# A change to a kernel

A Trainium2 kernel in raw Bass. Each change is traced through the code before it is run; then its result is given, and at the end why.

## The inputs

From the reference program:

~~~python
kernel_name = 'mk_recurrent_d1_jaxref_r8_5a8500'
~~~

The reference program's inputs, by name, type and shape:

~~~text
L0_attn_x: float32 [16, 512, 128]
L0_attn_time_maa_k: float32 [128]
L0_attn_time_maa_v: float32 [128]
L0_attn_time_maa_r: float32 [128]
L0_attn_time_decay: float32 [16]
L0_attn_time_faaaa: float32 [16]
L0_attn_Wr: float32 [128, 128]
L0_attn_br: float32 [128]
L0_attn_Wk: float32 [128, 128]
L0_attn_bk: float32 [128]
L0_attn_Wv: float32 [128, 128]
L0_attn_bv: float32 [128]
L0_attn_Wo: float32 [128, 128]
L0_attn_bo: float32 [128]
L0_ffn_gate_W: float32 [8, 128]
L0_ffn_w1_e: float32 [8, 128, 512]
L0_ffn_w3_e: float32 [8, 128, 512]
L0_ffn_w2_e: float32 [8, 512, 128]
L0_ffn_w1_s: float32 [8, 128, 64]
L0_ffn_w3_s: float32 [8, 128, 64]
L0_ffn_w2_s: float32 [8, 64, 128]
~~~

## The kernel

This version passes the check below. Parts that the changes do not touch are left out, as marked.

~~~python
from contextlib import ExitStack
import numpy as np
import concourse.bass as bass
from concourse import mybir
F32, F16, I32 = mybir.dt.float32, mybir.dt.float16, mybir.dt.int32
ALU = mybir.AluOpType
ACT = mybir.ActivationFunctionType
AX = mybir.AxisListType.X
P = 128
HEADS, HD = 16, 8
Q = 32
CH = P // Q
HPG = Q // HD
SEQ = 512
TPS = SEQ // P
EXPERTS, WIDTH = 8, 512
FC = WIDTH // P
EW = 3 * WIDTH
UNIT = 256
XS = SEQ + 2
SW = 2.0 ** 8
SA = 2.0 ** 8
SS = 2.0 ** 4
SY = 2.0 ** 6
CONST = {}
# ... lines 26 to 52 left out
def build(nc, nb, x, decay, per_head, maa, wT, bias, bias_rows, gateT, w1e, w3e, w2e, w1s, w3s, w2s, const, out):
    NTOK = nb * SEQ
    NT = NTOK // P
    SHARED = NTOK // UNIT
    ROUTED = 2 * NTOK // UNIT + EXPERTS - 1
    NU = SHARED + ROUTED
    NG = nb // 4
    NA = TPS * NG
    TPU = UNIT // P
    NTHR = NTOK // UNIT
    rows_in = nc.dram_tensor("sorted_rows", (ROUTED * UNIT, P), F32, kind="Internal").ap()
    rows_out = nc.dram_tensor("sorted_results", (ROUTED * UNIT, P), F32, kind="Internal").ap()
    ctx = ExitStack()
    with ctx:
        def sb(name, shape, dt=F32):
            return ctx.enter_context(nc.sbuf_tensor(name, shape, dt))
        def carve(*regions):
            left = [[r, 0] for r in regions]
            def take(shape, dt=F32):
                n = int(np.prod(shape[1:]))
                words = n if dt != F16 else n // 2
                for r in left:
                    if r[1] + words <= r[0].shape[1]:
                        v = r[0][:, r[1]:r[1] + words]
                        r[1] += words
                        break
                else:
                    raise ValueError("no room")
                if dt != F32:
                    v = v.bitcast(dt)
                names = "abc"[:len(shape) - 1]
                if len(names) > 1:
                    v = v.rearrange(f"p ({' '.join(names)}) -> p {' '.join(names)}", **dict(zip(names, shape[1:])))
                return v
            return take
        sems, waited = {}, {}
        def sem(name):
            if name not in sems:
                sems[name] = ctx.enter_context(nc.semaphore(name))
            return sems[name]
        def done(instruction, name, n=1):
            instruction.then_inc(sem(name), n)
        def wait(eng, name, n):
            key = (str(eng.engine), name)
            if n > waited.get(key, 0):
                waited[key] = n
                eng.wait_ge(sem(name), n)
        cst = sb("cst", [P, const.shape[1]])
        def C(name):
            at, n = CONST[name]
            return cst[:, at:at + n]
# ... lines 104 to 110 left out
        ffn = sb("ffn", [P, NT, P])
        before = sb("before", [P, P], F16)
# ... lines 113 to 121 left out
        psum = [ctx.enter_context(nc.psum_tensor(f"bank{i}", [P, 512], F32)) for i in range(8)]
        NXB = 3
# ... lines 124 to 127 left out
        take = carve(hidden[:, :])
# ... lines 129 to 132 left out
        NYB = 3
        ybuf = sb("ybuf", [P, NYB, TPU, P])
        take = carve(ffn[:, NT // 2:, :].rearrange("p a b -> p (a b)"))
        lg = take([P, NT, EXPERTS])
        ta = take([P, NT, EXPERTS])
# ... lines 138 to 142 left out
        zsum = sb("zsum", [P, NT])
        gates = [sb(f"gates{k}", [P, NT]) for k in range(2)]
        incl = take([P, EXPERTS, NT])
        posn = take([P, NT, EXPERTS])
# ... lines 147 to 162 left out
        wtmp = early([P, HEADS, Q])
        wk = sb("wk", [P, P])
        wb0 = early([P, Q])
        wb = sb("wb", [P, Q])
# ... lines 167 to 173 left out
        brk = sb("brk", [P, 2])
        brs = sb("brs", [P, 2])
        brm = sb("brm", [P, HPG])
        bro = early([P, 3 * P])
        brh = early([P, 3 * P], F16)
        brl = early([P, 3 * P], F16)
        brw = sb("brw", [P, 3 * P], F16)
        f2 = sb("f2", [P, P], F16)
        f2y = sb("f2y", [P, P], F16)
        slot16 = sb("slot16", [P, HPG])
        take = carve(wwords[:, :], hidden[:, :], rows[:, :, :].rearrange("p a b -> p (a b)"),
                     stage[:, :, :].rearrange("p a b -> p (a b)"))
        rh = take([P, 2, 512], F16)
        rl = take([P, 2, 512], F16)
        rm = take([P, 2, HPG, 512])
        k32 = take([P, 2, 512])
        kt = take([P, 2, 2, P])
        kth = take([P, 2, 4, P], F16)
        ktl = take([P, 2, 4, P], F16)
        vh = take([P, 2, 4, P], F16)
        vl = take([P, 2, 4, P], F16)
        v32 = take([P, 2, 4, P])
        a32 = take([P, 2, 512])
        NUM = 3
        um = take([P, NUM, 512])
# ... lines 199 to 205 left out
        yl = take([P, 2, 512], F16)
        picked = [take([P, 2, 4, P]) for k in range(2)]
        xin = take([P, 2, 4, P])
        mo = take([P, 2, 4, P])
        gt = take([P, 2, 512])
        res = take([P, 2, 512])
# ... lines 212 to 214 left out
        block = ctx.enter_context(nc.Block())
        pe, act, dve, pool, sp = {}, {}, {}, {}, {}
        V, A, T, G = nc.vector, nc.scalar, nc.tensor, nc.gpsimd
        def rep(ap, n):
            return ap.unsqueeze(2).to_broadcast([ap.shape[0], ap.shape[1], n])
        def rep_mid(ap, n):
            return ap.unsqueeze(1).to_broadcast([ap.shape[0], n, ap.shape[1]])
        def sp_start():
            for b in range(nb):
                done(nc.sync.dma_start(rows[:, b * TPS:(b + 1) * TPS, :], x_rows[b]), f"x_in{b}", 16)
                if b == 0:
                    done(nc.sync.dma_start(cst[:, :], const), "const_in", 16)
                    done(nc.sync.dma_start(gate32[:, :], gateT), "gate_in", 16)
                    for dst, src in ((dec, decay), (hdc, per_head), (mx, maa), (w32, wT), (brk, bias)):
                        done(nc.sync.dma_start(dst[:], src), "small_in", 16)
        def expert_of(k):
            return (k - 1) % (EXPERTS + 1)
        def sp_weights(k):
            s, e = k % 2, expert_of(k)
            if k >= 2:
                wait(nc.sync, "w_lo", k - 1)
            w1, w3, w2 = (w1s, w3s, w2s) if e == EXPERTS else (w1e[e], w3e[e], w2e[e])
            for i, w in enumerate((w1, w3, w2)):
                dst = stage[:, s, i * WIDTH:(i + 1) * WIDTH]
                if e == EXPERTS and i < 2:
                    w = w.rearrange("n d f -> d n f")
                    dst = dst.rearrange("p (n f) -> p n f", n=8)
# ... lines 242 to 245 left out
        def sp_zero():
            wait(nc.sync, "zeros", 1)
            n = ROUTED * UNIT
            z = zero_rows
            flat = rows_in.rearrange("(p a) d -> p (a d)", p=P)
            width, at = flat.shape[1], 0
            while at < width:
                k = min(z.shape[1], width - at)
                done(nc.sync.dma_start(flat[:, at:at + k], z[:, 0:k]), "zeroed", 16)
                at += k
# ... lines 256 to 260 left out
            done(V.tensor_copy(before[:, :], C("before")), "tri")
# ... lines 262 to 268 left out
        def pool_prologue():
            for t in (xh, xl):
                for b in range(nb):
                    done(G.memset(t[:, b * XS:b * XS + 2], 0.0), "zero_cols")
        def dve_stats(b):
            wait(V, f"x_in{b}", 16)
            for t in range(b * TPS, (b + 1) * TPS):
                done(V.bn_stats(stats[:, t, :], rows[:, t, :]), "bn")
            wait(V, "bn", (b + 1) * TPS)
            for t in range(b * TPS, (b + 1) * TPS):
                done(V.bn_aggr(mv[:, t, :], stats[:, t, :]), "mv")
            wait(V, "mv", (b + 1) * TPS)
            done(V.tensor_scalar(vare[:, b * TPS:(b + 1) * TPS], mv[:, b * TPS:(b + 1) * TPS, 1], 1e-5, None,
                                 ALU.add), "vare")
        def act_std(b):
            wait(A, "vare", b + 1)
            done(A.activation(std[:, b * TPS:(b + 1) * TPS], vare[:, b * TPS:(b + 1) * TPS], ACT.Sqrt), "std")
        def dve_norm(b):
            wait(V, "std", b + 1)
            done(V.reciprocal(rstd[:, b * TPS:(b + 1) * TPS], std[:, b * TPS:(b + 1) * TPS]), "rstd")
            wait(V, "rstd", b + 1)
            for t in range(b * TPS, (b + 1) * TPS):
                done(V.tensor_scalar(rows[:, t, :], rows[:, t, :], mv[:, t, 0:1], rstd[:, t:t + 1],
                                     ALU.subtract, ALU.mult), "normed")
        def pe_flip(b):
            wait(T, "const_in", 16)
            wait(T, "normed", (b + 1) * TPS)
            if b >= 4:
                wait(T, "x_lo", b - 3)
            for t in range(TPS):
                i = T.transpose(psum[b % 4][:, t * P:(t + 1) * P], rows[:, b * TPS + t, :], C("ident"))
            done(i, "flipped")
        def act_flip(b):
            wait(A, "flipped", b + 1)
            done(A.copy(xh[:, b * XS + 2:(b + 1) * XS], psum[b % 4][:, :]), "x_hi")
        def dve_flip(b):
            wait(V, "x_hi", b + 1)
            done(V.tensor_tensor(xl[:, b * XS + 2:(b + 1) * XS], psum[b % 4][:, :], xh[:, b * XS + 2:(b + 1) * XS],
                                 ALU.subtract), "x_lo")
        def pe_gate(b):
            wait(T, "gate_s", 3)
            wait(T, "x_lo", b + 1)
            for t in range(TPS):
                at = b * XS + 2 + t * P
                o = psum[7][:, (b * TPS + t) * EXPERTS:(b * TPS + t + 1) * EXPERTS]
                T.matmul(o, xh[:, at:at + P], gateh[:, :], start=True, stop=False)
                T.matmul(o, xh[:, at:at + P], gatel[:, :], start=False, stop=False)
                i = T.matmul(o, xl[:, at:at + P], gateh[:, :], start=False, stop=True)
            done(i, "logits")
        def act_split_w(k):
            s, e = k % 2, expert_of(k)
            wait(A, "w_scaled", k + 1)
            done(A.copy(wh[:, e * EW:(e + 1) * EW], stage[:, s, :]), "w_hi")
        def pool_split_w(k):
            s, e = k % 2, expert_of(k)
            wait(G, f"w_in{s}", 48 * (k // 2 + 1))
            done(G.tensor_scalar(stage[:, s, :], stage[:, s, :], SW, None, ALU.mult), "w_scaled")
            wait(G, "w_scaled", k + 1)
            wait(G, "w_hi", k + 1)
            done(G.tensor_tensor(wl[:, e * EW:(e + 1) * EW], stage[:, s, :], wh[:, e * EW:(e + 1) * EW],
                                 ALU.subtract), "w_lo")
        def dve_route():
            n = [0]
            def link(i):
                n[0] += 1
                done(i, "route")
                wait(V, "route", n[0])
# ... lines 336 to 383 left out
            done(V.tensor_scalar(gates[0][:, :], zsum[:, :], 0.5, None, ALU.mult), "gates")
            wait(V, "gates", 1)
            done(V.tensor_tensor(gates[1][:, :], tc_[:, :], gates[0][:, :], ALU.mult), "gates")
        def act_route():
            wait(A, "shifted", 2)
            done(A.activation(ta[:, :, :], ta[:, :, :], ACT.Exp, scale=1.0 / SW), "exps")
            done(A.activation(tc_[:, :], tc_[:, :], ACT.Exp, scale=1.0 / SW), "exps")
        ROUTE_CHOSEN = 1 + 5 * 2 + 1 + 1
        def pe_route():
            wait(T, "tri", 2)
            wait(T, "route", ROUTE_CHOSEN)
            m = chosen[:, :, :].rearrange("p t e -> p (t e)")
            T.matmul(psum[0][:, 0:NT * EXPERTS], before[:, :], m, start=True, stop=True)
            done(T.matmul(psum[1][:, 0:NT * EXPERTS], ones16[:, :], m, start=True, stop=True), "counts")
        def pool_scatter():
            wait(G, "places", 2)
            wait(G, "normed", NT)
            wait(G, "zeroed", 16 * zero_dmas)
            for t in range(NT):
                for k in range(2):
                    done(G.indirect_dma_start(rows_in, bass.IndirectOffsetOnAxis(pos[k][:, t:t + 1], 0),
                                              rows[:, t, :], None), "scattered", 16)
        def routed(v):
            return v >= SHARED
        def sp_sorted(v):
            r = v - SHARED
            wait(nc.sync, "scattered", 16 * 2 * NT)
            if r >= NXB:
                wait(nc.sync, "s_flipped", r - NXB + 1)
            done(nc.sync.dma_start(srows[:, r % NXB, :, :],
                                   rows_in[r * UNIT:(r + 1) * UNIT, :].rearrange("(t p) d -> p t d", p=P)),
                 f"s_in{r % NXB}", 16)
        def pe_sorted(v):
            r = v - SHARED
            wait(T, f"s_in{r % NXB}", 16 * (r // NXB + 1))
            if r == 0:
                wait(T, "route", ROUTE_CHOSEN)
            if r >= 2:
                wait(T, "s_lo", r - 1)
            for t in range(TPU):
                i = T.transpose(psum[6 + r % 2][:, t * P:(t + 1) * P], srows[:, r % NXB, t, :], C("ident"))
            done(i, "s_flipped")
        def act_sorted(v):
            r = v - SHARED
            wait(A, "s_flipped", r + 1)
            if r >= NXB:
                wait(A, "up", 2 * (v - NXB + 1))
            done(A.copy(sxh[:, r % NXB, :], psum[6 + r % 2][:, 0:UNIT]), "s_hi")
        def dve_sorted(v):
            r = v - SHARED
            wait(V, "s_hi", r + 1)
            done(V.tensor_tensor(sxl[:, r % NXB, :], psum[6 + r % 2][:, 0:UNIT], sxh[:, r % NXB, :],
                                 ALU.subtract), "s_lo")
        expert_at = {}
        def weights(v, part, c):
            at = part * WIDTH + c * P
            if not routed(v):
                at += EXPERTS * EW
                return wh[:, at:at + P], wl[:, at:at + P]
            d = bass.ds(expert_at[v] + at, P)
            return wh[:, d], wl[:, d]
# ... lines 445 to 471 left out
        def act_up(v, h):
            i = 2 * v + h
            wait(A, "up", i + 1)
            if i == 0:
                wait(A, "aconst_ready", 1)
            if i >= 2:
                wait(A, "gated", i - 1)
            done(A.activation(sg[:, i % 2, :], psum[2 * (i % 2)][:, :], ACT.Silu, scale=1.0 / SW), "silu")
        def dve_up(v, h):
            i = 2 * v + h
            wait(V, "silu", i + 1)
            if i >= 2:
                wait(V, "gu_lo", i - 1)
            done(V.tensor_tensor(gu[:, i % 2, :], sg[:, i % 2, :], psum[2 * (i % 2) + 1][:, :], ALU.mult), "gated")
        def act_split(v, h):
            i = 2 * v + h
            wait(A, "gated", i + 1)
            if v >= 2:
                wait(A, "down", v - 1)
            done(A.copy(guh[:, v % 2, h * 2 * UNIT:(h + 1) * 2 * UNIT], gu[:, i % 2, :]), "gu_hi")
        def dve_split(v, h):
            i = 2 * v + h
            wait(V, "gu_hi", i + 1)
            s = slice(h * 2 * UNIT, (h + 1) * 2 * UNIT)
            done(V.tensor_tensor(gul[:, v % 2, s], gu[:, i % 2, :], guh[:, v % 2, s], ALU.subtract), "gu_lo")
        def pe_down(v):
            wait(T, "gu_lo", 2 * v + 2)
            if v >= 2:
                wait(T, "y_out", v - 1)
            for c in range(FC):
                a, b = weights(v, 2, c)
# ... lines 503 to 523 left out
        def sp_down(v):
            r = v - SHARED
            if r >= 0:
                wait(nc.sync, "y_out", v + 1)
                done(nc.sync.dma_start(rows_out[r * UNIT:(r + 1) * UNIT, :].rearrange("(t p) d -> p t d", p=P),
                                       ybuf[:, r % NYB, :, :]), f"y_stored{r % NYB}", 16)
        def act_aconst():
            wait(A, "small_in", 80)
            done(A.activation(rate[:, :], dec[:, :], ACT.Exp), "rates")
            done(A.activation(rates[:, :], hdc[:, 0:HEADS], ACT.Exp), "rates")
            wait(A, "rates", 5)
            done(A.activation(wmat[:, :, :], wtmp[:, :, :], ACT.Exp, scale=-1.0), "decays")
            done(A.activation(wk[:, :].rearrange("p (h n) -> p h n", n=HD), rep(rates[:, :], HD), ACT.Exp,
                              scale=C("to_end")), "decays")
            done(A.activation(wb0[:, :], C("step"), ACT.Exp, scale=nrate[:, :]), "decays")
            done(A.activation(ws[:, :], rate[:, :], ACT.Exp, scale=-float(Q)), "decays")
        def dve_aconst():
            n = [0]
            def link(i):
                n[0] += 1
                done(i, "aconst")
                wait(V, "aconst", n[0])
# ... lines 546 to 550 left out
            link(V.tensor_scalar(nrate[:, :], rate[:, :], -1.0, None, ALU.mult))
            done(V.tensor_tensor(wtmp[:, :, :], rep(rates[:, :], Q), rep_mid(C("gap"), HEADS), ALU.mult), "rates")
            wait(V, "decays", 4)
            link(V.tensor_tensor(wmat[:, :, :], wmat[:, :, :], rep_mid(C("later"), HEADS), ALU.mult))
            link(V.tensor_tensor(wtmp[:, :, :], rep(hdc[:, HEADS:2 * HEADS], Q), rep_mid(C("same"), HEADS), ALU.mult))
            link(V.tensor_tensor(wmat[:, :, :], wmat[:, :, :], wtmp[:, :, :], ALU.add))
            link(V.tensor_scalar(wb[:, :], wb0[:, :], SY / SS / SW, None, ALU.mult))
            link(V.tensor_scalar(omx[:, :], mx[:, :], -1.0, 1.0, ALU.mult, ALU.add))
            for i in range(3):
                link(V.tensor_scalar(ws32[:, i, :], w32[:, i, :], omx[:, i:i + 1], SW, ALU.mult, ALU.mult))
                link(V.tensor_scalar(ws32[:, 3 + i, :], w32[:, i, :], mx[:, i:i + 1], SW, ALU.mult, ALU.mult))
            link(V.tensor_scalar(ws32[:, 6, :], w32[:, 3, :], SW, None, ALU.mult))
            link(V.tensor_copy(wph[:, :, :], ws32[:, :, :]))
            link(V.tensor_tensor(wpl[:, :, :], ws32[:, :, :], wph[:, :, :], ALU.subtract))
            link(V.tensor_scalar(brs[:, :], brk[:, :], SW, None, ALU.mult))
            link(V.tensor_scalar(brm[:, :], C("slot"), brs[:, 0:1], None, ALU.mult))
            wait(V, "bias_in", 32)
            link(V.tensor_scalar(bro[0:2, :], bro[0:2, :], SW, None, ALU.mult))
            link(V.tensor_copy(brh[0:2, :], bro[0:2, :]))
            link(V.tensor_tensor(brl[0:2, :], bro[0:2, :], brh[0:2, :], ALU.subtract))
            link(V.memset(brw[:, :], 0.0))
            link(V.tensor_scalar(bro[0:2, :], brh[0:2, :], C("ident")[0:2, 0:1], None, ALU.mult))
            link(V.scalar_tensor_tensor(brw[0:2, :], brl[0:2, :], C("ident")[0:2, 1:2], bro[0:2, :],
                                        ALU.mult, ALU.add))
            link(V.tensor_copy(f2[:, :], C("first2")))
            done(V.tensor_copy(f2y[:, :], C("first2y")), "aconst_ready")
        def dve_state0():
            wait(V, "down", NU)
            done(V.memset(st[:, :, :, :], 0.0), "ready")
        def sp_bias():
            for i in range(2):
                done(nc.sync.dma_start(bro[i:i + 1, :], bias_rows), "bias_in", 16)
        def where(u):
            return u // NG, u % NG
        def cols(t, g, shift):
            def of(tt):
                v = t[:, 4 * g * XS:4 * (g + 1) * XS].rearrange("p (b s) -> p b s", s=XS)
                return v[:, :, 2 + tt * P - shift:2 + (tt + 1) * P - shift]
            return of
        KV, PR, PK, PO = (0, 1), 2, 3, 4
        proj_order = []
        def prow(u, k):
            return proj_order.index((u, k))
        def wait_left(eng, n):
            u, k = proj_order[n]
            if k == PK:
                wait(eng, "k32", u + 1)
            else:
                wait(eng, "proj_free", sum(kk != PK for _, kk in proj_order[:n + 1]))
        def pe_proj(u, k):
            tt, g = where(u)
            n = prow(u, k)
            o = psum[n % 2]
            if n >= 2:
                wait_left(T, n - 2)
            if u == 0 and k == 0:
                wait(T, "ready", 1)
                wait(T, "zero_cols", 2 * nb)
                wait(T, "aconst_ready", 1)
            if k not in KV:
                i = 0
                for shift in range(2):
                    mh, ml = cols(xh, g, shift)(tt), cols(xl, g, shift)(tt)
                    wsl = 3 * shift + k - PR
                    for a, m in ((wph, mh), (wph, ml), (wpl, mh)):
                        j = T.matmul(o[:, :], a[:, wsl, :], m, start=(i == 0), stop=(i == 5))
                        i += 1
            else:
                for s in range(2):
                    b = 2 * k + s
                    oo = o[:, s * 256:(s + 1) * 256]
                    T.matmul(oo, f2[:, :], brw[:, 0:256], start=True, stop=False)
                    i = 0
                    for shift in range(2):
                        ch, cl = cols(xh, g, shift)(tt)[:, b, :], cols(xl, g, shift)(tt)[:, b, :]
                        for a, m in ((ch, wph), (ch, wpl), (cl, wph)):
                            j = T.matmul(oo, a, m[:, 3 * shift + 1:3 * shift + 3, :].rearrange("p a d -> p (a d)"),
                                         start=False, stop=(i == 5))
                            i += 1
            done(j, "proj")
        def act_proj(u, k):
            n, s = prow(u, k), u % 2
            o = psum[n % 2]
            wait(A, "proj", n + 1)
            if u >= 2:
                wait(A, "av", 16 * (u - 1))
                wait(A, "inter", 4 * (u - 1))
            if k in KV:
                wait(A, "kdec", 2 * u + k + 1)
                v3 = o[:, :].rearrange("p (s c) -> p s c", s=2)
                done(A.copy(vh[:, s, 2 * k:2 * k + 2, :], v3[:, :, P:2 * P]), "proj_hi")
                done(A.copy(v32[:, s, 2 * k:2 * k + 2, :], v3[:, :, P:2 * P]), "v32")
                done(A.copy(kth[:, s, 2 * k:2 * k + 2, :], kt[:, k, :, :]), "kt_hi")
            elif k == PR:
                done(A.activation(rh[:, s, :], o[:, :], ACT.Identity, bias=brs[:, 0:1]), "proj_hi")
                for q in range(HPG):
                    done(A.activation(rm[:, s, q, :], o[:, :], ACT.Identity, bias=brm[:, q:q + 1],
                                      scale=C("slot")[:, q:q + 1]), "rmask")
            else:
                done(A.activation(k32[:, s, :], o[:, :], ACT.Identity, bias=brs[:, 1:2]), "k32")
        def dve_proj1(u, k):
            n = prow(u, k)
            if k in KV:
                wait(V, "proj", n + 1)
                if u >= 1:
                    wait(V, "kt_lo", 2 * u + k - 1)
                v3 = psum[n % 2][:, :].rearrange("p (s c) -> p s c", s=2)
                done(V.tensor_tensor(kt[:, k, :, :], v3[:, :, 0:P], rep_mid(wk[:, :], 2), ALU.mult), "kdec")
        def dve_proj2(u, k):
            n, s = prow(u, k), u % 2
            o = psum[n % 2]
            if k in KV:
                wait(V, "proj_hi", 3 * u + k + 1)
                b = slice(2 * k, 2 * k + 2)
                v3 = o[:, :].rearrange("p (s c) -> p s c", s=2)
                wait(V, "v32", 2 * u + k + 1)
                done(V.tensor_tensor(vl[:, s, b, :], v3[:, :, P:2 * P], vh[:, s, b, :], ALU.subtract),
                     "proj_free")
                wait(V, "kt_hi", 2 * u + k + 1)
                done(V.tensor_tensor(ktl[:, s, b, :], kt[:, k, :, :], kth[:, s, b, :], ALU.subtract),
                     "kt_lo")
            elif k == PR:
                wait(V, "proj_hi", 3 * u + k + 1)
                wait(V, "rmask", 4 * (u + 1))
                done(V.scalar_tensor_tensor(rl[:, s, :], o[:, :], brs[:, 0:1], rh[:, s, :],
                                            ALU.add, ALU.subtract), "proj_free")
        def of_step(j):
            return j // 4, j % 4, j // 4 % NG
        def last_step(j):
            u, c, _ = of_step(j)
            return j - 1 if c else 4 * (u - NG) + 3
        def version(j):
            u, c, _ = of_step(j)
            return (4 * where(u)[0] + c) % 2
        def pe_inter(j):
            u, c, g = of_step(j)
            if c == 0 and u >= 1:
                wait(T, "yint", u)
            wait(T, "state_lo", j + 1)
            wait_left(T, prow(u, PR))
            for b in range(4):
                o = psum[7][:, b * P + c * Q:b * P + (c + 1) * Q]
                S = slice(b * P, (b + 1) * P)
                R = slice(b * P + c * Q, b * P + (c + 1) * Q)
                T.matmul(o, sh[:, j % 2, S], rh[:, u % 2, R], start=True, stop=False)
                T.matmul(o, sh[:, j % 2, S], rl[:, u % 2, R], start=False, stop=False)
                k = T.matmul(o, sl[:, j % 2, S], rh[:, u % 2, R], start=False, stop=True)
            done(k, "inter")
        def pe_update(j):
            u, c, g = of_step(j)
            wait(T, "kt_lo", 2 * u + 2)
            if j >= 1:
                wait(T, "um", j)
            R = slice(c * Q, (c + 1) * Q)
            for b in range(4):
                o = psum[6][:, b * P:(b + 1) * P]
                T.matmul(o, kth[R, u % 2, b, :], vh[R, u % 2, b, :], start=True, stop=False)
                T.matmul(o, kth[R, u % 2, b, :], vl[R, u % 2, b, :], start=False, stop=False)
                k = T.matmul(o, ktl[R, u % 2, b, :], vh[R, u % 2, b, :], start=False, stop=True)
            done(k, "upd")
        def dve_update(j):
            wait(V, "upd", j + 1)
            if j >= NUM:
                wait(V, "state", j - NUM + 1)
            done(V.tensor_tensor(um[:, j % NUM, :].rearrange("p (b d) -> p b d", b=4),
                                 psum[6][:, :].rearrange("p (b d) -> p b d", b=4),
                                 rep_mid(C("head"), 4), ALU.mult), "um")
        def dve_state(j):
            u, c, g = of_step(j)
            wait(V, "um", j + 1)
            if last_step(j) >= 0:
                wait(V, "state", last_step(j) + 1)
                wait(V, "state_lo", last_step(j) + 1)
            a = version(j)
            done(V.scalar_tensor_tensor(st[:, g, 1 - a, :], st[:, g, a, :], ws[:, 0:1], um[:, j % NUM, :],
                                        ALU.mult, ALU.add), "state")
        def act_state(j):
            u, c, g = of_step(j)
            if last_step(j) >= 0:
                wait(A, "state", last_step(j) + 1)
            else:
                wait(A, "ready", 1)
            if j >= 2:
                wait(A, "inter", j - 1)
            done(A.copy(sh[:, j % 2, :], st[:, g, version(j), :]), "state_hi")
        def pool_state(j):
            u, c, g = of_step(j)
            wait(G, "state_hi", j + 1)
            done(G.tensor_tensor(sl[:, j % 2, :], st[:, g, version(j), :], sh[:, j % 2, :], ALU.subtract),
                 "state_lo")
        def pe_local_av(u, b):
# ... lines 742 to 744 left out
            for g in range(CH):
                if u < NA:
                    if g == 0:
                        wait(T, "rmask", 4 * (u + 1))
                        wait(T, "k32", u + 1)
                        if i >= 2:
                            wait(T, "a_dec", i - 1)
                    R = slice(g * Q, (g + 1) * Q)
                    wait(T, "local", 4 * i + g)
                    for c in range(CH):
                        X = slice(b * P + c * Q, b * P + (c + 1) * Q)
# ... lines 756 to 758 left out
                if n >= 0:
# ... lines 760 to 764 left out
                    R = slice(c * Q, (c + 1) * Q)
                    wait(T, "av", 4 * n + c)
                    for m in range(CH):
                        M, N = slice(m * Q, (m + 1) * Q), slice(m * P, (m + 1) * P)
# ... lines 769 to 771 left out
        def dve_local(u, b):
            i = 4 * u + b
            wait(V, "local", 4 * (i + 1))
            if i >= 2:
                wait(V, "av", 4 * (i - 1))
            done(V.tensor_tensor(a32[:, i % 2, :], psum[2 + i % 2][:, :],
                                 wmat[:, :, :].rearrange("p h i -> p (h i)"), ALU.mult), "a_dec")
        def act_av(u, b):
            i = 4 * u + b
            wait(A, "av", 4 * (i + 1))
            if u >= 2:
                wait(A, "y32", u - 1)
            y4 = psum[4 + i % 2][:, :].rearrange("p (c q i) -> p c q i", c=CH, q=HPG)
            done(A.mul(yacc[:, u % 2, b, :].rearrange("p (c i) -> p c i", c=CH), y4[:, :, 0, :],
                       C("slot_y")[:, 0:1]), "ysel0")
# ... lines 787 to 796 left out
        def dve_join1(u):
            s = u % 2
            wait(V, "inter", 4 * (u + 1))
            done(V.tensor_tensor(yint[:, s, :].rearrange("p (a i) -> p a i", i=Q),
                                 psum[7][:, :].rearrange("p (a i) -> p a i", i=Q),
                                 rep_mid(wb[:, :], 16), ALU.mult), "yint")
        def dve_join2(u):
            s = u % 2
            wait(V, "yint", u + 1)
            wait(V, "ysel", 12 * (u + 1))
            if u >= 2:
                wait(V, "y_lo", u - 1)
            done(V.tensor_tensor(y32[:, s, :], yint[:, s, :], yacc[:, s, :, :].rearrange("p b d -> p (b d)"),
                                 ALU.add), "y32")
        def act_join(u):
            s = u % 2
            wait(A, "y32", u + 1)
            if u >= 2:
                wait(A, "proj", prow(u - 2, PO) + 1)
            done(A.copy(yh[:, s, :], y32[:, s, :]), "y_hi")
        def dve_join3(u):
            s = u % 2
            wait(V, "y_hi", u + 1)
            done(V.tensor_tensor(yl[:, s, :], y32[:, s, :], yh[:, s, :], ALU.subtract), "y_lo")
        def pe_out(u):
            s, n = u % 2, prow(u, PO)
            wait(T, "y_lo", u + 1)
            wait_left(T, n - 2)
            for b in range(4):
                o = psum[n % 2][:, b * P:(b + 1) * P]
                D = slice(b * P, (b + 1) * P)
                T.matmul(o, f2y[:, :], brw[:, 2 * P:3 * P], start=True, stop=False)
                T.matmul(o, yh[:, s, D], wph[:, 6, :], start=False, stop=False)
                T.matmul(o, yh[:, s, D], wpl[:, 6, :], start=False, stop=False)
                k = T.matmul(o, yl[:, s, D], wph[:, 6, :], start=False, stop=True)
            done(k, "proj")
        def tile(u, b):
            tt, g = where(u)
            return (4 * g + b) * TPS + tt
        def sp_fetch(u):
            tt, g = where(u)
            wait(nc.sync, "down", NU)
            if u >= 2:
                wait(nc.sync, "res", u - 1)
            done(nc.sync.dma_start(xin[:, u % 2, :, :], x_unit[g, tt]), f"x_again{u % 2}", 16)
        def pool_fetch(u, b):
            if u == 0 and b == 0:
                wait(G, "down", NU)
                for i in range(NYB):
                    wait(G, f"y_stored{i}", 16 * len(range(i, ROUTED, NYB)))
            if u >= 2:
                wait(G, "moe", 4 * (u - 1))
            t = tile(u, b)
            for k in range(2):
                done(G.indirect_dma_start(picked[k][:, u % 2, b, :], None, rows_out,
                                          bass.IndirectOffsetOnAxis(pos[k][:, t:t + 1], 0)),
                     f"picked{u % 2}", 16)
        def pool_moe(u):
            s = u % 2
            tt, g = where(u)
            wait(G, f"picked{s}", 16 * 8 * (u // 2 + 1))
            wait(G, "y_out", SHARED)
            wait(G, "gates", 2)
            of = lambda a: a[:, 4 * g * TPS:4 * (g + 1) * TPS]
            share = of(ffn).rearrange("p (b t) d -> p b t d", t=TPS)[:, :, tt, :]
            for k in range(2):
                gate = of(gates[k]).rearrange("p (b t) -> p b t", t=TPS)[:, :, tt]
                if k == 1 and u >= 2:
                    wait(G, "moe_silu", u - 1)
                done(G.tensor_tensor(picked[k][:, s, :, :], picked[k][:, s, :, :], rep(gate, P), ALU.mult), "moe")
            wait(G, "moe", 4 * u + 1)
            done(G.tensor_tensor(mo[:, s, :, :], picked[0][:, s, :, :], share, ALU.add), "moe")
            wait(G, "moe", 4 * u + 3)
            done(G.tensor_tensor(mo[:, s, :, :], mo[:, s, :, :], picked[1][:, s, :, :], ALU.add), "moe")
        def act_moe(u):
            s = u % 2
            wait(A, "moe", 4 * (u + 1))
            if u >= 2:
                wait(A, "res", u - 1)
            done(A.activation(gt[:, s, :], mo[:, s, :, :].rearrange("p b d -> p (b d)"), ACT.Silu), "moe_silu")
        def dve_end(u):
            s, n = u % 2, prow(u, PO)
            wait(V, "proj", n + 1)
            wait(V, "moe_silu", u + 1)
            if u >= 2:
                wait(V, f"stored{s}", 16 * (u // 2))
            done(V.scalar_tensor_tensor(res[:, s, :], psum[n % 2][:, :], 1.0 / SY / SW, gt[:, s, :],
                                        ALU.mult, ALU.mult), "proj_free")
            wait_left(V, n)
            wait(V, f"x_again{s}", 16 * (u // 2 + 1))
            done(V.tensor_tensor(res[:, s, :], res[:, s, :], xin[:, s, :, :].rearrange("p b d -> p (b d)"),
                                 ALU.add), "res")
        def sp_end(u):
            tt, g = where(u)
            wait(nc.sync, "res", u + 1)
            done(nc.sync.dma_start(out_unit[g, tt], res[:, u % 2, :].rearrange("p (b d) -> p b d", b=4)),
                 f"stored{u % 2}", 16)
        stages = {
            "start": dict(sp=sp_start, dve=dve_prologue, pool=pool_prologue),
            "bias": dict(sp=sp_bias),
            "weights_in": dict(sp=sp_weights),
            "zero": dict(sp=sp_zero),
            "stats": dict(dve=dve_stats, act=act_std),
            "norm": dict(dve=dve_norm),
            "flip": dict(pe=pe_flip, act=act_flip),
            "flip2": dict(dve=dve_flip),
            "gate": dict(pe=pe_gate),
            "split_w": dict(act=act_split_w, pool=pool_split_w),
            "route": dict(dve=dve_route, act=act_route, pe=pe_route, pool=pool_scatter),
            "aconst": dict(act=act_aconst, dve=dve_aconst),
            "sorted_in": dict(sp=sp_sorted),
            "sorted": dict(pe=pe_sorted, act=act_sorted, dve=dve_sorted),
            "up": dict(pe=pe_up, act=act_up, dve=dve_up),
            "split": dict(act=act_split, dve=dve_split),
            "down": dict(pe=pe_down, act=act_down, sp=sp_down),
            "state0": dict(dve=dve_state0),
            "proj": dict(pe=pe_proj, act=act_proj, dve=dve_proj1),
            "proj2": dict(dve=dve_proj2),
            "inter": dict(pe=pe_inter),
            "update": dict(pe=pe_update, dve=dve_update),
            "state": dict(dve=dve_state),
            "state_parts": dict(act=act_state, pool=pool_state),
            "products": dict(pe=pe_local_av),
            "local": dict(dve=dve_local),
            "av": dict(act=act_av, dve=dve_av),
            "join_state": dict(dve=dve_join1),
            "join": dict(dve=dve_join2, act=act_join),
            "join2": dict(dve=dve_join3),
            "out": dict(pe=pe_out),
            "x_again": dict(sp=sp_fetch),
            "fetch": dict(pool=pool_fetch),
            "moe": dict(pool=pool_moe, act=act_moe),
            "end": dict(dve=dve_end, sp=sp_end),
        }
        plan = [("start",), ("bias",), ("weights_in", 0), ("weights_in", 1), ("zero",)]
        split = 0
        for b in range(nb + 2):
            if b < nb:
                plan.append(("stats", b))
            if 1 <= b <= nb:
                plan += [("norm", b - 1), ("flip", b - 1)]
            if b >= 2:
                plan += [("flip2", b - 2), ("gate", b - 2)]
            if (b >= nb // 2 or b >= 6) and split <= EXPERTS:
                plan.append(("split_w", split))
                if split + 2 <= EXPERTS:
                    plan.append(("weights_in", split + 2))
                split += 1
        for k in range(split, EXPERTS + 1):
            plan.append(("split_w", k))
            if k + 2 <= EXPERTS:
                plan.append(("weights_in", k + 2))
        plan.append(("route",))
        plan.append(("aconst",))
        for v in range(NU + 1):
            if v < NU:
                if routed(v):
                    for w in range(v + 2, v + 3) if v > SHARED else range(v, v + 3):
                        if w < NU:
                            plan.append(("sorted_in", w))
                    for w in range(v + 1, v + 2) if v > SHARED else range(v, v + 2):
                        if w < NU:
                            plan.append(("sorted", w))
                for h in range(2):
                    plan += [("up", v, h), ("split", v, h)]
            if v > 0:
                plan.append(("down", v - 1))
        def proj(u, k):
            proj_order.append((u, k))
            return ("proj", u, k)
        plan += [("state0",), ("x_again", 0)]
        for k in range(4):
            plan += [proj(0, k), ("proj2", 0, k)]
        plan += [("state_parts", 0), ("update", 0), ("update", 1)]
        NJ = 4 * NA
        for u in range(NA + 1):
            for i in range(4 if u < NA else 3):
                j = 4 * u + i
                more = u + 1 < NA
                if u < NA:
                    plan += [("inter", j), ("state", j)]
                    if i == 3:
                        plan.append(("join_state", u))
                    if j + 1 < NJ:
                        plan.append(("state_parts", j + 1))
                    if more:
                        plan.append(proj(u + 1, i))
                    if j + 2 < NJ:
                        plan.append(("update", j + 2))
                    if more and i == 0:
                        plan.append(("x_again", u + 1))
                    plan.append(("fetch", u, i))
                if i == 2 and u > 0:
                    proj_order.append((u - 1, PO))
                    plan.append(("out", u - 1))
                if u < NA or i == 0:
                    plan.append(("products", u, i))
                if u < NA:
                    plan.append(("local", u, i))
                if more:
                    plan.append(("proj2", u + 1, i))
                if i == 2 and u > 0:
                    plan.append(("end", u - 1))
                last = (u, i - 1) if i else (u - 1, 3)
                if 0 <= last[0] < NA:
                    plan.append(("av", *last))
                if i == 0 and u > 0:
                    plan.append(("join", u - 1))
                if i == 1 and u > 0:
                    plan += [("join2", u - 1), ("moe", u - 1)]
        def run(kind):
            for name, *args in plan:
                if kind in stages[name]:
                    stages[name][kind](*args)
        @block.sync
        def _(e):
            run("sp")
            for s in range(2):
                e.wait_ge(sem(f"stored{s}"), 16 * len(range(s, NA, 2)))
        @block.gpsimd
        def _(e):
            run("pool")
        @block.scalar
        def _(e):
            run("act")
        @block.vector
        def _(e):
            run("dve")
        @block.tensor
        def _(e):
            run("pe")
def kernel(**inputs):
    import concourse.bacc as bacc
    from concourse.bass_utils import run_bass_kernel_spmd
    a = {k[3:]: np.asarray(v) for k, v in inputs.items()}
    x = np.ascontiguousarray(a["attn_x"])
    nb = x.shape[0]
    arrays = {
        "x": x,
# ... lines 1036 to 1038 left out
        "wT": np.stack([a["attn_Wr"].T, a["attn_Wk"].T, a["attn_Wv"].T, a["attn_Wo"].T], 1),
        "bias": np.stack([a["attn_br"], a["attn_bk"]], 1),
        "bias_rows": np.concatenate([a["attn_bk"], a["attn_bv"], a["attn_bo"]])[None, :],
        "gateT": a["ffn_gate_W"].T,
# ... lines 1043 to 1048 left out
    aps = {k: nc.dram_tensor(k, v.shape, mybir.dt.from_np(v.dtype), kind="ExternalInput").ap()
           for k, v in arrays.items()}
    out = nc.dram_tensor("out", x.shape, F32, kind="ExternalOutput").ap()
    build(nc, nb, *[aps[k] for k in arrays], out)
    return run_bass_kernel_spmd(nc, [arrays], core_ids=[0]).results[0]["out"]
~~~

## The check

Each version is built for the chip and then run in the instruction-level simulator with its race detector on. The run must end, and the outputs must be finite and agree with the reference within bounds. A version can fail by a data race, a semaphore race, a deadlock, NaN or inf, wrong values, a read of memory that it has not written, or a refusal by the build. The simulator fills memory that was never written with NaN and refuses most reads of bytes that still belong to an earlier tile.

## Change 1, to the kernel above

~~~diff
--- before.py
+++ after.py
@@ -183,6 +183,7 @@
         slot16 = sb("slot16", [P, HPG])
         take = carve(wwords[:, :], hidden[:, :], rows[:, :, :].rearrange("p a b -> p (a b)"),
                      stage[:, :, :].rearrange("p a b -> p (a b)"))
+        r32 = take([P, 2, 512])
         rh = take([P, 2, 512], F16)
         rl = take([P, 2, 512], F16)
         rm = take([P, 2, HPG, 512])
@@ -587,16 +588,16 @@
                 v = t[:, 4 * g * XS:4 * (g + 1) * XS].rearrange("p (b s) -> p b s", s=XS)
                 return v[:, :, 2 + tt * P - shift:2 + (tt + 1) * P - shift]
             return of
-        KV, PR, PK, PO = (0, 1), 2, 3, 4
+        PR, KV, PK, PO = 0, (1, 2), 3, 4
         proj_order = []
         def prow(u, k):
             return proj_order.index((u, k))
         def wait_left(eng, n):
             u, k = proj_order[n]
-            if k == PK:
-                wait(eng, "k32", u + 1)
+            if k in (PR, PK):
+                wait(eng, "r32" if k == PR else "k32", u + 1)
             else:
-                wait(eng, "proj_free", sum(kk != PK for _, kk in proj_order[:n + 1]))
+                wait(eng, "proj_free", sum(kk not in (PR, PK) for _, kk in proj_order[:n + 1]))
         def pe_proj(u, k):
             tt, g = where(u)
             n = prow(u, k)
@@ -611,13 +612,13 @@
                 i = 0
                 for shift in range(2):
                     mh, ml = cols(xh, g, shift)(tt), cols(xl, g, shift)(tt)
-                    wsl = 3 * shift + k - PR
+                    wsl = 3 * shift + (k == PK)
                     for a, m in ((wph, mh), (wph, ml), (wpl, mh)):
                         j = T.matmul(o[:, :], a[:, wsl, :], m, start=(i == 0), stop=(i == 5))
                         i += 1
             else:
                 for s in range(2):
-                    b = 2 * k + s
+                    b = 2 * KV.index(k) + s
                     oo = o[:, s * 256:(s + 1) * 256]
                     T.matmul(oo, f2[:, :], brw[:, 0:256], start=True, stop=False)
                     i = 0
@@ -633,47 +634,54 @@
             o = psum[n % 2]
             wait(A, "proj", n + 1)
             if u >= 2:
-                wait(A, "av", 16 * (u - 1))
+                wait(A, "local", 16 * (u - 1))
                 wait(A, "inter", 4 * (u - 1))
+                if k in KV:
+                    wait(A, "av", 16 * (u - 1))
             if k in KV:
-                wait(A, "kdec", 2 * u + k + 1)
+                i = KV.index(k)
+                wait(A, "kdec", 2 * u + i + 1)
                 v3 = o[:, :].rearrange("p (s c) -> p s c", s=2)
-                done(A.copy(vh[:, s, 2 * k:2 * k + 2, :], v3[:, :, P:2 * P]), "proj_hi")
-                done(A.copy(v32[:, s, 2 * k:2 * k + 2, :], v3[:, :, P:2 * P]), "v32")
-                done(A.copy(kth[:, s, 2 * k:2 * k + 2, :], kt[:, k, :, :]), "kt_hi")
+                done(A.copy(vh[:, s, 2 * i:2 * i + 2, :], v3[:, :, P:2 * P]), "v_hi")
+                done(A.copy(v32[:, s, 2 * i:2 * i + 2, :], v3[:, :, P:2 * P]), "v32")
+                done(A.copy(kth[:, s, 2 * i:2 * i + 2, :], kt[:, i, :, :]), "kt_hi")
             elif k == PR:
-                done(A.activation(rh[:, s, :], o[:, :], ACT.Identity, bias=brs[:, 0:1]), "proj_hi")
-                for q in range(HPG):
-                    done(A.activation(rm[:, s, q, :], o[:, :], ACT.Identity, bias=brm[:, q:q + 1],
-                                      scale=C("slot")[:, q:q + 1]), "rmask")
+                if u >= 2:
+                    wait(A, "r_lo", u - 1)
+                done(A.activation(r32[:, s, :], o[:, :], ACT.Identity, bias=brs[:, 0:1]), "r32")
+                wait(A, "r32", u + 1)
+                done(A.copy(rh[:, s, :], r32[:, s, :]), "r_hi")
             else:
                 done(A.activation(k32[:, s, :], o[:, :], ACT.Identity, bias=brs[:, 1:2]), "k32")
+        def act_mask(u, q):
+            s = u % 2
+            done(A.mul(rm[:, s, q, :], r32[:, s, :], C("slot")[:, q:q + 1]), "rmask")
         def dve_proj1(u, k):
             n = prow(u, k)
             if k in KV:
+                i = KV.index(k)
                 wait(V, "proj", n + 1)
                 if u >= 1:
-                    wait(V, "kt_lo", 2 * u + k - 1)
+                    wait(V, "kt_lo", 2 * u + i - 1)
                 v3 = psum[n % 2][:, :].rearrange("p (s c) -> p s c", s=2)
-                done(V.tensor_tensor(kt[:, k, :, :], v3[:, :, 0:P], rep_mid(wk[:, :], 2), ALU.mult), "kdec")
+                done(V.tensor_tensor(kt[:, i, :, :], v3[:, :, 0:P], rep_mid(wk[:, :], 2), ALU.mult), "kdec")
         def dve_proj2(u, k):
             n, s = prow(u, k), u % 2
             o = psum[n % 2]
             if k in KV:
-                wait(V, "proj_hi", 3 * u + k + 1)
-                b = slice(2 * k, 2 * k + 2)
+                i = KV.index(k)
+                b = slice(2 * i, 2 * i + 2)
                 v3 = o[:, :].rearrange("p (s c) -> p s c", s=2)
-                wait(V, "v32", 2 * u + k + 1)
+                wait(V, "v_hi", 2 * u + i + 1)
+                wait(V, "v32", 2 * u + i + 1)
                 done(V.tensor_tensor(vl[:, s, b, :], v3[:, :, P:2 * P], vh[:, s, b, :], ALU.subtract),
                      "proj_free")
-                wait(V, "kt_hi", 2 * u + k + 1)
-                done(V.tensor_tensor(ktl[:, s, b, :], kt[:, k, :, :], kth[:, s, b, :], ALU.subtract),
+                wait(V, "kt_hi", 2 * u + i + 1)
+                done(V.tensor_tensor(ktl[:, s, b, :], kt[:, i, :, :], kth[:, s, b, :], ALU.subtract),
                      "kt_lo")
             elif k == PR:
-                wait(V, "proj_hi", 3 * u + k + 1)
-                wait(V, "rmask", 4 * (u + 1))
-                done(V.scalar_tensor_tensor(rl[:, s, :], o[:, :], brs[:, 0:1], rh[:, s, :],
-                                            ALU.add, ALU.subtract), "proj_free")
+                wait(V, "r_hi", u + 1)
+                done(V.tensor_tensor(rl[:, s, :], r32[:, s, :], rh[:, s, :], ALU.subtract), "r_lo")
         def of_step(j):
             return j // 4, j % 4, j // 4 % NG
         def last_step(j):
@@ -687,7 +695,7 @@
             if c == 0 and u >= 1:
                 wait(T, "yint", u)
             wait(T, "state_lo", j + 1)
-            wait_left(T, prow(u, PR))
+            wait(T, "r_lo", u + 1)
             for b in range(4):
                 o = psum[7][:, b * P + c * Q:b * P + (c + 1) * Q]
                 S = slice(b * P, (b + 1) * P)
@@ -851,23 +859,31 @@
                 done(G.indirect_dma_start(picked[k][:, u % 2, b, :], None, rows_out,
                                           bass.IndirectOffsetOnAxis(pos[k][:, t:t + 1], 0)),
                      f"picked{u % 2}", 16)
-        def pool_moe(u):
+        def pool_moe(u, part):
             s = u % 2
             tt, g = where(u)
-            wait(G, f"picked{s}", 16 * 8 * (u // 2 + 1))
-            wait(G, "y_out", SHARED)
-            wait(G, "gates", 2)
-            of = lambda a: a[:, 4 * g * TPS:4 * (g + 1) * TPS]
-            share = of(ffn).rearrange("p (b t) d -> p b t d", t=TPS)[:, :, tt, :]
-            for k in range(2):
-                gate = of(gates[k]).rearrange("p (b t) -> p b t", t=TPS)[:, :, tt]
-                if k == 1 and u >= 2:
+            def of_unit(a):
+                v = a[:, 4 * g * TPS:4 * (g + 1) * TPS]
+                if len(a.shape) == 2:
+                    return v.rearrange("p (b t) -> p b t", t=TPS)[:, :, tt]
+                return v.rearrange("p (b t) d -> p b t d", t=TPS)[:, :, tt, :]
+            p0, p1, m = picked[0][:, s, :, :], picked[1][:, s, :, :], mo[:, s, :, :]
+            if part == 0:
+                wait(G, f"picked{s}", 16 * 8 * (u // 2 + 1))
+                wait(G, "y_out", SHARED)
+                wait(G, "gates", 2)
+                i = G.tensor_tensor(p0, p0, rep(of_unit(gates[0]), P), ALU.mult)
+            elif part == 1:
+                i = G.tensor_tensor(p1, p1, rep(of_unit(gates[1]), P), ALU.mult)
+            elif part == 2:
+                if u >= 2:
                     wait(G, "moe_silu", u - 1)
-                done(G.tensor_tensor(picked[k][:, s, :, :], picked[k][:, s, :, :], rep(gate, P), ALU.mult), "moe")
-            wait(G, "moe", 4 * u + 1)
-            done(G.tensor_tensor(mo[:, s, :, :], picked[0][:, s, :, :], share, ALU.add), "moe")
-            wait(G, "moe", 4 * u + 3)
-            done(G.tensor_tensor(mo[:, s, :, :], mo[:, s, :, :], picked[1][:, s, :, :], ALU.add), "moe")
+                wait(G, "moe", 4 * u + 1)
+                i = G.tensor_tensor(m, p0, of_unit(ffn), ALU.add)
+            else:
+                wait(G, "moe", 4 * u + 3)
+                i = G.tensor_tensor(m, m, p1, ALU.add)
+            done(i, "moe")
         def act_moe(u):
             s = u % 2
             wait(A, "moe", 4 * (u + 1))
@@ -912,8 +928,10 @@
             "state0": dict(dve=dve_state0),
             "proj": dict(pe=pe_proj, act=act_proj, dve=dve_proj1),
             "proj2": dict(dve=dve_proj2),
+            "mask": dict(act=act_mask),
             "inter": dict(pe=pe_inter),
-            "update": dict(pe=pe_update, dve=dve_update),
+            "update": dict(pe=pe_update),
+            "own_blocks": dict(dve=dve_update),
             "state": dict(dve=dve_state),
             "state_parts": dict(act=act_state, pool=pool_state),
             "products": dict(pe=pe_local_av),
@@ -925,7 +943,8 @@
             "out": dict(pe=pe_out),
             "x_again": dict(sp=sp_fetch),
             "fetch": dict(pool=pool_fetch),
-            "moe": dict(pool=pool_moe, act=act_moe),
+            "moe": dict(pool=pool_moe),
+            "gating": dict(act=act_moe),
             "end": dict(dve=dve_end, sp=sp_end),
         }
         plan = [("start",), ("bias",), ("weights_in", 0), ("weights_in", 1), ("zero",)]
@@ -966,44 +985,47 @@
             return ("proj", u, k)
         plan += [("state0",), ("x_again", 0)]
         for k in range(4):
-            plan += [proj(0, k), ("proj2", 0, k)]
-        plan += [("state_parts", 0), ("update", 0), ("update", 1)]
+            plan += [proj(0, k), ("proj2", 0, k), ("mask", 0, k)]
+        plan += [("state_parts", 0), ("update", 0), ("own_blocks", 0), ("update", 1), ("own_blocks", 1)]
+        plan += [("fetch", 0, b) for b in range(4)]
         NJ = 4 * NA
         for u in range(NA + 1):
             for i in range(4 if u < NA else 3):
                 j = 4 * u + i
-                more = u + 1 < NA
-                if u < NA:
+                now, more = u < NA, u + 1 < NA
+                if now:
                     plan += [("inter", j), ("state", j)]
                     if i == 3:
                         plan.append(("join_state", u))
                     if j + 1 < NJ:
                         plan.append(("state_parts", j + 1))
-                    if more:
-                        plan.append(proj(u + 1, i))
-                    if j + 2 < NJ:
-                        plan.append(("update", j + 2))
-                    if more and i == 0:
+                    plan.append(("moe", u, i))
+                if more:
+                    plan += [proj(u + 1, i), ("fetch", u + 1, i)]
+                    if i == 0:
                         plan.append(("x_again", u + 1))
-                    plan.append(("fetch", u, i))
                 if i == 2 and u > 0:
                     proj_order.append((u - 1, PO))
                     plan.append(("out", u - 1))
-                if u < NA or i == 0:
+                if now or i == 0:
                     plan.append(("products", u, i))
-                if u < NA:
+                if now and j + 2 < NJ:
+                    plan.append(("update", j + 2))
+                if now:
                     plan.append(("local", u, i))
                 if more:
-                    plan.append(("proj2", u + 1, i))
+                    plan += [("proj2", u + 1, i), ("mask", u + 1, i)]
                 if i == 2 and u > 0:
                     plan.append(("end", u - 1))
+                if now and j + 2 < NJ:
+                    plan.append(("own_blocks", j + 2))
                 last = (u, i - 1) if i else (u - 1, 3)
                 if 0 <= last[0] < NA:
                     plan.append(("av", *last))
                 if i == 0 and u > 0:
-                    plan.append(("join", u - 1))
+                    plan += [("join", u - 1), ("gating", u - 1)]
                 if i == 1 and u > 0:
-                    plan += [("join2", u - 1), ("moe", u - 1)]
+                    plan.append(("join2", u - 1))
         def run(kind):
             for name, *args in plan:
                 if kind in stages[name]:
~~~

### Trace

1. The diff, hunk by hunk.
 - carve: a new `r32`, [P,2,512] F32, 1024 words, placed before `rh`.
 - Unit kinds: PR=0, KV=(1,2), PK=3, PO=4. `wait_left` uses `r32`/`k32` for PR/PK and `proj_free` for the rest.
 - pe_proj: `wsl` and `b` are re-indexed.
 - act_proj: WAR waits are split. PR writes `r32`, then `rh`. `act_mask` fills `rm` from `r32`. Semaphore `proj_hi` becomes `v_hi` and `r_hi`.
 - dve_proj1/2: indices become `i`, and `rl` comes from `r32` with semaphore `r_lo`.
 - pe_inter waits `r_lo`.
 - pool_moe is cut into four parts.
 - Stages: `mask`, `own_blocks` and `gating` are separate.
 - Plan: fetch runs a unit ahead, `update` follows `products`, and `own_blocks` comes late.

2. Space and aliasing of `r32`. The visible takes sum to about 19k words, but `wwords`, `hidden` and lines 199-205 and 212-214 are not printed, so the total cannot be formed. Every later take may now land elsewhere in wwords, hidden, rows or stage. Could a moved buffer be written while FFN data is still live? The first `r32` write follows `proj`, and PE's first projection waits `ready`, which follows `wait(V, "down", NU)`. `xin` and `picked` writes wait `down` NU themselves. `mo` follows `picked`, and `um` follows `upd`. Readers of `rows` (scatter DMAs) are upstream of `sorted_in`, hence of `down`. Readers of `stage` are upstream of the weights. The moved bytes are guarded.

3. Projection operands. PR gives `wsl`=0 and 3; PK gives 1 and 4, as `k - PR` gave before. KV 1,2 give `b`=0,1 and 2,3. `u == 0 and k == 0` is now PR, still first on PE, so the waits `ready`, `zero_cols` and `aconst_ready` stay at the head.

4. Bank release. Order: n=0 PR (bank 0), 1 KV, 2 KV (bank 0), 3 PK (bank 1), then 4 to 7 for unit 1, 8 to 10 for unit 2, PO(0) at 11, PK(2) at 12, PR(3) at 13. n=2 waits `r32`≥1. Is anything else still reading the PR bank? The masks now use `A.mul(rm..., r32...)` and `rl` uses `r32`, both SBUF, so the `r32` activation is the only PSUM reader. n=3 waits `proj_free`≥1, from `vl` of k=1. n=13 waits for PO(0): non-PR/PK entries up to 11 are 1,2,5,6,9,10,11, so 7. DVE increments them in that order, since proj2(2,2) precedes end(0) in round 1, i=2. KV readers are serialized: `kdec`, then the Act copies, then `vl`. No two engines meet in a bank.

5. The `r32` chain. RAW into `rh`: `wait(A, "r32", u + 1)`. The masks follow that wait on the same queue. `rl` waits `r_hi` u+1, which implies `r32`. WAR for slot s at u=2: DVE's read is covered by `wait(A, "r_lo", 1)`, and so is Act's copy, since DVE waited `r_hi` first; the four masks of unit 0 are covered by `wait(A, "local", 16)`, since PE waited `rmask`≥4 before its local products. `rh`/`rl` WAR: `inter`≥4(u-1), and DVE inherits it through `r_hi`.

6. Was the narrowed wait enough for `rm` and `k32`? `local`≥16(u-1): four increments per (u,b), as `wait(T, "local", 4 * i + g)` and dve_local's `4 * (i + 1)` show, so at u=2 all sixteen of unit 0. The local product is the section that waits `rmask` and `k32`. KV retains `av`≥16(u-1). The body of pe_local_av is partly left out, so its exact operands are not printed. `kth`/`vh` are also read by update. For unit 0, update(3) is issued in round 0, i=1, before inter(3) in i=3; the Trainium skill states that matmuls complete in program order, so `inter`≥4 covers it.

7. Counters. `v_hi`, `v32`, `kdec`, `kt_hi`: two per unit, waited at 2u+i+1. `kt` reuse waits `kt_lo` 2u+i-1: u=1, i=0 gives 1, that is, ktl(0,0). `rmask`: masks (u,0..3) give four, matching `4 * (u + 1)`. `C("slot")[:, q:q+1]` in `A.mul` has the same form as act_av's `slot_y`. The value (o+br)·slot equals the old slot·o + slot·br. No printed line still waits `proj_hi`; hidden ones cannot be checked.

8. Update placement. At i=2 of round u, update(4u+4) needs `kt_lo`≥2(u+1)+2, and the second KV now arrives at i=2 as well. Does PE block work it needs? PE: inter, proj(u+1,2), out(u-1), products(u,2), update. DVE: state, kdec, local(u,2), proj2(u+1,2), end, own_blocks. local(u,2) needs only products(u,2), issued before the update; proj2 needs Act's copies of the already issued projection. No cycle. The last trip skips it, as j+2≥NJ.

9. own_blocks. update(j+2) waits `um`≥j+2, from own_blocks(j+1) at the end of the previous i. state(j) needs `um`≥j+1, which is older. The prologue alternates update 0, own 0, update 1, own 1, so `um`≥1 is met. The `um` slot at j'=3 waits `state`≥1, and state(0) and state(1) precede own_blocks(3).

10. Pool. Parts 0 to 3 of unit u go to i=0..3, so `moe` reads 4u+1, 4u+2, 4u+3, 4u+4. Part 1 has no wait, but its picked and gates waits sit in part 0 on the same queue, and its rows come from DMA, not from part 0. Part 2 waits 4u+1 and `moe_silu`≥u-1, which guards `mo` reuse at its first write. Part 3 waits 4u+3, which covers parts 1 and 2 by in-order count.
 Fetch(u+1) overwrites the slot of unit u-1 and waits `moe`≥4u: at u=1, fetch(2) waits 4, all of unit 0. `picked{s}` needs 128 per use and cannot get the next 128 early. fetch(0,0) still waits `down` and every `y_stored`.

11. Gating and end. gating(u-1), in round u, i=0, waits `moe`≥4u, produced in round u-1, and `res`≥u-2, from end(u-3) in round u-2. Part 2 of unit u, at i=2, waits `moe_silu`≥u-1, from gating(u-2) in round u-1. end(u-1) at i=2 needs `moe_silu`≥u, set at i=0. The final gating(NA-1) is in round NA, i=0, with all parts issued. No wait points forward on its own queue. `of_unit` uses `.shape` on handles: `gates` has rank 2 and `ffn` rank 3, giving the same views as before.

12. Weighing. No fault followed from a printed line. Riskiest new access: the `r32` overwrite at u≥2, closed by `wait(A, "r_lo", u - 1)` together with `wait(A, "local", 16 * (u - 1))`. Residual risk is the unformed carve total and hidden lines of pe_local_av that might name the removed semaphore. The forecast is a pass.

Verdict before the run: it passes the check (chance of passing: 84 in 100).

### Result

The version passed the check.

## Why change 1 passed

A near version deadlocked:

~~~text
DeadlockException: Deadlock detected!
simulate(): machine quiescent with 11 timeline(s) still parked — deadlock:
  Core 0: DVE waits for PE, PE waits for DVE.
  Core 0: DVE is stuck at I-5355 (TensorTensor, kernel.py:723): upd (Sem200) is 4 and must be >= 5. PE I-23847 (Matmult, kernel.py:717) would add 1, but comes 12 instructions after I-23835, where PE is stuck; 59 more instructions would add to it.
  Core 0: PE is stuck at I-23835 (EventSemaphore, just before kernel.py:715): kt_lo (Sem199) is 3 and must be >= 4. DVE I-5363 (TensorTensor, kernel.py:680) would add 1, but comes 5 instructions after I-5355, where DVE is stuck; 28 more instructions would add to it.
[cut]
~~~

From that version to this one:

~~~diff
--- before.py
+++ after.py
@@ -931,5 +931,6 @@
             "mask": dict(act=act_mask),
             "inter": dict(pe=pe_inter),
-            "update": dict(pe=pe_update, dve=dve_update),
+            "update": dict(pe=pe_update),
+            "own_blocks": dict(dve=dve_update),
             "state": dict(dve=dve_state),
             "state_parts": dict(act=act_state, pool=pool_state),
@@ -986,5 +987,5 @@
         for k in range(4):
             plan += [proj(0, k), ("proj2", 0, k), ("mask", 0, k)]
-        plan += [("state_parts", 0), ("update", 0), ("update", 1)]
+        plan += [("state_parts", 0), ("update", 0), ("own_blocks", 0), ("update", 1), ("own_blocks", 1)]
         plan += [("fetch", 0, b) for b in range(4)]
         NJ = 4 * NA
@@ -1017,4 +1018,6 @@
                 if i == 2 and u > 0:
                     plan.append(("end", u - 1))
+                if now and j + 2 < NJ:
+                    plan.append(("own_blocks", j + 2))
                 last = (u, i - 1) if i else (u - 1, 3)
                 if 0 <= last[0] < NA:
~~~

The change moves the second KV projection of unit u+1 from i=1 to i=2, because `PR, KV, PK, PO = 0, (1, 2), 3, 4`. At u=0, i=2 the plan issues update 4, whose `wait(T, "kt_lo", 2 * u + 2)` needs 4. Unit 0 gives two increments and proj2(1,1) a third; the fourth comes from proj2(1,2), in the same i=2 on DVE.

So DVE must reach proj2(1,2) before it waits for update 4. The line that ensures this is `plan.append(("own_blocks", j + 2))`, placed after proj2 and `end`, with `"own_blocks": dict(dve=dve_update)` separating it from PE's half.

The near version kept `dve=dve_update` in "update", which the plan puts before `local` and `proj2`. Its message shows the cycle: DVE is parked at I-5355 with `upd` 4 and 5 needed; PE is parked at I-23835 with `kt_lo` 3 and 4 needed; the missing increment, I-5363, comes 5 instructions behind DVE's own wait. The rule comes from the code and the message: an engine's queue runs its waits in program order, so a wait must not stand ahead of the increment it depends on.

In the earlier kernel the joint stage was safe because both KV projections were done by i=1.

On a chip. No chip run of this version is shown, and a pass in the simulator leaves that open.

The trace in hindsight. Step 8 decided it: it found that the second KV "now arrives at i=2" and listed DVE's order with own_blocks after proj2(u+1,2), which is the order the near version lacked. Step 12 named the `r32` overwrite as the riskiest access instead; that hazard is closed by the `r_lo` and `local` waits, but the run shows the update order was the tighter place. Step 2's "about 19k words" fits the takes printed in the kernel before the change, which recount to 18,944; with r32 they come to 19,968. The other counts recompute. Steps 2, 6 and 7 rested on left-out lines: the carve total, the operands of pe_local_av, and any remaining wait on `proj_hi`. The pass settles these for the simulator: the space suffices, and no hidden wait for a removed increment blocks the run.

To carry over. When a change delays a producer by one plan step, recheck each stage that holds two engines' halves: on the consumer's queue, its wait must come after any increment on that same queue that the other engine needs first.
